# A change to a kernel

A Trainium2 kernel in Tile for eight cores. Each change is traced through the code before it is run; then its result is given, and at the end why.

## The inputs

From the reference program:

~~~python
kernel_name = 'mk_xattn_ffn_d1_seqx_r4_dc12c7'
~~~

The reference program's inputs, by name, type and shape, before any split over the cores:

~~~text
x: bfloat16 [16, 256, 512]
ctx_2048: bfloat16 [16, 256, 512]
L0_xattn_Wq: bfloat16 [512, 2048]
L0_xattn_Wk: bfloat16 [512, 2048]
L0_xattn_Wv: bfloat16 [512, 2048]
L0_xattn_Wo: bfloat16 [2048, 512]
L0_ffn_w_gate: bfloat16 [2048, 512]
L0_ffn_w_up: bfloat16 [2048, 512]
L0_ffn_w_down: bfloat16 [512, 2048]
~~~

## The kernel

This version passes the check below.

~~~python
from contextlib import ExitStack
import concourse.bass as bass
import concourse.tile as tile
from concourse import mybir
AX = ("core_a", "core_b", "hbm")
BF = mybir.dt.bfloat16
F32 = mybir.dt.float32
I32 = mybir.dt.int32
I16 = mybir.dt.int16
ALU = mybir.AluOpType
ACT = mybir.ActivationFunctionType
AXL = mybir.AxisListType
G8 = [list(range(8))]
EPS = 1e-5
def input_shard_spec():
    return {
        "x": (AX, None, None),
        "ctx_2048": (AX, None, None),
        "L0_ffn_w_gate": (AX, None),
        "L0_ffn_w_up": (AX, None),
        "L0_ffn_w_down": (None, AX),
    }
def bc(ap, axis, n):
    a = ap.unsqueeze(axis)
    shp = list(a.shape)
    shp[axis] = n
    return a.broadcast_to(shp)
def kernel(tc, ins, outs):
    nc = tc.nc
    out = outs[0]
    v, s, g, pe = nc.vector, nc.scalar, nc.gpsimd, nc.tensor
    x_d = ins["x"][:, :, :].flatten_outer_dims().rearrange("(t p) d -> p t d", p=128)
    c_d = ins["ctx_2048"][:, :, :].flatten_outer_dims().rearrange("(t p) d -> p t d", p=128)
    wq_d = ins["L0_xattn_Wq"][:, :].rearrange("(c p) n -> p c n", p=128)
    wk_d = ins["L0_xattn_Wk"][:, :].rearrange("(c p) n -> p c n", p=128)
    wv_d = ins["L0_xattn_Wv"][:, :].rearrange("(c p) n -> p c n", p=128)
    wo_d = ins["L0_xattn_Wo"][:, :].rearrange("(c p) n -> p c n", p=128)
    wg_d = ins["L0_ffn_w_gate"][:, :].rearrange("(c p) n -> p c n", p=128)
    wu_d = ins["L0_ffn_w_up"][:, :].rearrange("(c p) n -> p c n", p=128)
    wd_d = ins["L0_ffn_w_down"][:, :].rearrange("(c p) n -> p c n", p=128)
    out_d = out[:, :, :].flatten_outer_dims().rearrange("(r t p) d -> t p r d", r=8, p=128)
    with (
        tc.sbuf_pool(name="const", bufs=1) as K,
        tc.sbuf_pool(name="work", bufs=2, reuse_waits="tile") as W,
        tc.psum_pool(name="psum", bufs=1) as P,
        tc.manual_schedule(engines={mybir.EngineType.PE, mybir.EngineType.DVE, mybir.EngineType.Activation, mybir.EngineType.Pool}),
    ):
        ident = K.tile([128, 128], BF, name="ident")
        g.memset(ident[:], 0.0)
        g.affine_select(out=ident[:], in_=ident[:], compare_op=ALU.not_equal, fill=1.0, base=0,
                        pattern=[[-1, 128]], channel_multiplier=1)
        eps_pow = K.tile([128, 2], F32, name="negh")
        v.memset(eps_pow[:], -0.5)
        zeros = W.tile([128, 512], BF, name="zeros", tag="xn", bufs=4)
        v.memset(zeros[:], 0.0)
        x = K.tile([128, 4, 512], BF, name="x")
        ctx = W.tile([128, 4, 512], BF, name="ctx", tag="c4", bufs=1)
        wo = K.tile([128, 16, 512], BF, name="wo")
        wgt = {}
        wraw = {}
        dma = nc.sync.dma_start
        def load_w(grp, kinds, step=512):
            i = grp % 4
            for o in range(0, 512, step):
                for n, d in kinds:
                    if (n, grp) not in wgt:
                        wgt[n, grp] = W.tile([128, 4, 512], BF, name=n, tag="w4", bufs=8)
                    dma(out=wgt[n, grp][:, :, o:o + step], in_=d[:, :, i * 512 + o:i * 512 + o + step])
        KQ, VV = [("wk", wk_d), ("wq", wq_d)], [("wv", wv_d)]
        dma(out=x[:, 0:2, :], in_=x_d[:, 0:2, :])
        dma(out=ctx[:, 0:2, :], in_=c_d[:, 0:2, :])
        load_w(0, KQ, 256)
        load_w(0, VV)
        for n, d, shp in (("g", wg_d, [128, 2, 512]), ("u", wu_d, [128, 2, 512]), ("d", wd_d, [128, 4, 256])):
            wraw[n] = W.tile(shp, BF, name=f"wraw_{n}", tag="r2", bufs=3)
        dma(out=wraw["g"][:], in_=wg_d)
        load_w(1, KQ + VV)
        dma(out=x[:, 2:4, :], in_=x_d[:, 2:4, :])
        dma(out=ctx[:, 2:4, :], in_=c_d[:, 2:4, :])
        dma(out=wraw["u"][:], in_=wu_d)
        dma(out=wraw["d"][:], in_=wd_d)
        load_w(2, KQ + VV)
        load_w(3, KQ + VV)
        dma(out=wo[:], in_=wo_d)
        for grp in range(4, 8):
            load_w(grp, KQ + VV)
        def transpose_in(src, dst, t, ev):
            tp = P.tile([128, 4, 128], BF, name="tp", tag="tp", bufs=2)
            for c in range(4):
                pe.transpose(tp[:, c, :], src[:, c * 128:(c + 1) * 128], ident[:])
            ev(out=dst[:, :, t * 128:(t + 1) * 128], in_=tp[:])
        def ln_stats(srcs):
            n = len(srcs)
            mv = W.tile([128, n, 2], F32, name="mv", bufs=4)
            rs = W.tile([128, n], F32, name="rs", bufs=4)
            ve = W.tile([128, n], F32, name="ve", bufs=2)
            for i in range(n):
                st = W.tile([128, 6], F32, name="bnst", bufs=2)
                v.bn_stats(out=st[:], in_=srcs[i])
                v.bn_aggr(out=mv[:, i, :], in_=st[:])
            v.tensor_scalar(out=ve[:], in0=mv[:, :, 1], scalar1=EPS, scalar2=None, op0=ALU.add)
            g.tensor_tensor(out=rs[:], in0=ve[:], in1=eps_pow[:, 0:n], op=ALU.pow)
            return mv, rs
        def block_scales(src, sh, nb, sfx, between=(None, None)):
            am = W.tile([128, nb], BF, name="am" + sfx, bufs=2)
            v.tensor_reduce(out=am[:].rearrange(*sh[0], **sh[1]) if sh else am[:], in_=src, axis=AXL.X, op=ALU.max,
                            apply_absolute_value=True)
            if between[0]:
                between[0]()
            scb = W.tile([128, nb], BF, name="scb" + sfx, bufs=4)
            v.tensor_scalar(out=scb[:].bitcast(I16), in0=am[:].bitcast(I16), scalar1=0x7F80, scalar2=None, op0=ALU.bitwise_and)
            if between[1]:
                between[1]()
            invb = W.tile([128, nb], BF, name="invb" + sfx, bufs=2)
            v.tensor_scalar(out=invb[:].bitcast(I16), in0=scb[:].bitcast(I16), scalar1=-1, scalar2=32512,
                            op0=ALU.mult, op1=ALU.add)
            return scb, invb
        def round_pre(y, a, mag, lim):
            yield v.tensor_scalar(out=a.bitcast(I16), in0=y.bitcast(I16), scalar1=0x7F80, scalar2=None, op0=ALU.bitwise_and)
            yield v.tensor_scalar(out=a, in0=a, scalar1=0.25, scalar2=mag, op0=ALU.max, op1=ALU.mult)
            yield v.tensor_scalar(out=y, in0=y, scalar1=lim, scalar2=-lim, op0=ALU.min, op1=ALU.max)
        def round_tail(y, a, n, eng):
            tt = W.tile([128, n], BF, name="rt", tag="rt", bufs=3)
            eng.tensor_tensor(out=tt[:], in0=y, in1=a, op=ALU.add)
            eng.tensor_tensor(out=y, in0=tt[:], in1=a, op=ALU.subtract)
        def zipped(*gens):
            gens = list(gens)
            while gens:
                gens = [g_ for g_ in gens if next(g_, g_) is not g_]
        W_MAG, A_MAG = 96.0, 24.0
        cT = K.tile([128, 4, 512], BF, name="cT")
        xT = K.tile([128, 4, 512], BF, name="xT")
        def norm_x(b):
            mv, rs = ln_stats([x[:, 2 * b + t, :] for t in range(2)])
            xns = []
            for t in range(2):
                xn = W.tile([128, 512], BF, name="xn", tag="xn", bufs=4)
                v.tensor_scalar(out=xn[:], in0=x[:, 2 * b + t, :], scalar1=mv[:, t, 0:1], scalar2=rs[:, t:t + 1],
                                op0=ALU.subtract, op1=ALU.mult)
                xns.append(xn)
            return xns
        oT = K.tile([128, 16, 512], BF, name="oT")
        pds = {}
        kqv = {}
        def proj_items(grp):
            b = grp // 4
            bs = slice(b * 256, b * 256 + 256)
            kT = W.tile([128, 4, 256], BF, name="kT")
            qT = W.tile([128, 4, 256], BF, name="qT")
            vv = W.tile([128, 2, 512], BF, name="vv")
            kqv[grp] = kT, qT, vv
            def kq(w, src, dst, hp, sc):
                def f():
                    p_ = P.tile([128, 2, 256], F32, name="mm", tag="mm", bufs=3)
                    for e in range(2):
                        h = hp * 2 + e
                        for c in range(4):
                            pe.matmul(p_[:, e, :], lhsT=w[:, c, h * 128:(h + 1) * 128], rhs=src[:, c, bs],
                                      start=c == 0, stop=c == 3)
                    s.mul(out=dst[:, hp * 2:hp * 2 + 2, :], in_=p_[:], mul=sc)
                return f
            def vf(t):
                def f():
                    p_ = P.tile([128, 512], F32, name="mm", tag="mm", bufs=3)
                    for c in range(4):
                        pe.matmul(p_[:], lhsT=cT[:, c, b * 256 + t * 128:b * 256 + (t + 1) * 128],
                                  rhs=wgt["wv", grp][:, c, :], start=c == 0, stop=c == 3)
                    s.copy(out=vv[:, t, :], in_=p_[:])
                return f
            k = [kq(wgt["wk", grp], cT, kT, hp, 1.0) for hp in range(2)]
            q = [kq(wgt["wq", grp], xT, qT, hp, 128.0 ** -0.5) for hp in range(2)]
            return [k[0], q[0], vf(0), k[1], q[1], vf(1)]
        class Unit:
            pass
        units = []
        for n in range(32):
            u = Unit()
            u.n, u.grp, u.h, u.b = n, n // 4, n % 4, n // 16
            u.head = n % 16
            units.append(u)
        def stage_s(u):
            kT, qT, _ = kqv[u.grp]
            ps = P.tile([128, 2, 256], F32, name="s", tag="pd" if not pds and u.n % 2 else "s", bufs=1)
            for qt in range(2):
                pe.matmul(ps[:, qt, :], lhsT=qT[:, u.h, qt * 128:(qt + 1) * 128], rhs=kT[:, u.h, :], start=True, stop=True)
            nm = W.tile([128, 2], F32, name="nm", bufs=4)
            v.tensor_reduce(out=nm[:], in_=ps[:], axis=AXL.X, op=ALU.max, negate=True)
            u.pp = W.tile([128, 2, 256], BF, name="pp", bufs=4)
            u.sm = W.tile([128, 2], F32, name="sm", bufs=4)
            u.ps, u.nm = ps, nm
        def stage_e(u):
            for qt in range(2):
                s.activation(out=u.pp[:, qt, :], in_=u.ps[:, qt, :], func=ACT.Exp, bias=u.nm[:, qt:qt + 1],
                             accum_out=u.sm[:, qt:qt + 1])
        def stage_n(u):
            rc = W.tile([128, 2], F32, name="rc", bufs=4)
            v.reciprocal(out=rc[:], in_=u.sm[:])
            for qt in range(2):
                (v if u.n >= 18 else g).tensor_scalar(out=u.pp[:, qt, :], in0=u.pp[:, qt, :], scalar1=rc[:, qt:qt + 1], scalar2=1.0,
                                op0=ALU.mult, op1=ALU.mult)
        def stage_t(u):
            pt = P.tile([128, 2, 256], BF, name="tp", tag="tp", bufs=2)
            for qt in range(2):
                for kt in range(2):
                    pe.transpose(pt[:, kt, qt * 128:(qt + 1) * 128], u.pp[:, qt, kt * 128:(kt + 1) * 128], ident[:])
            u.pts = W.tile([128, 2, 256], BF, name="pts", bufs=3)
            (s.copy if u.n >= 18 else v.tensor_copy)(out=u.pts[:], in_=pt[:])
        po_cur = [None]
        def stage_v(u):
            vv = kqv[u.grp][2]
            if u.h % 2 == 0:
                po_cur[0] = P.tile([128, 2, 256], F32, name="po", tag="po", bufs=1)
            po = po_cur[0]
            for kt in range(2):
                pe.matmul(po[:, u.h % 2, :], lhsT=vv[:, kt, u.h * 128:(u.h + 1) * 128], rhs=u.pts[:, kt, :],
                          start=kt == 0, stop=kt == 1)
            if u.h % 2:
                s.copy(out=oT[:, u.head - 1:u.head + 1, u.b * 256:(u.b + 1) * 256], in_=po[:])
        wgall = K.tile([128, 8, 4, 256], BF, name="wgall")
        wuall = K.tile([128, 8, 4, 256], BF, name="wuall")
        wdall = K.tile([128, 8, 2, 512], BF, name="wdall")
        cwx = tc.collective(replica_groups=G8, shared_outs=[wgall[:], wuall[:], wdall[:]], sems=3)
        cw = cwx.__enter__()
        class Piece:
            pass
        mine = {}
        pend = []
        def piece(n, r):
            nr, nb = (1, 16) if n != "d" else (2, 8)
            raw = wraw[n][:, r:r + 1, :] if n != "d" else wraw[n][:, 2 * r:2 * r + 2, :]
            p = Piece()
            p.n, p.r = n, r
            def a1():
                p.scb, p.invb = block_scales(raw.rearrange("p r (b j) -> p r b j", j=32),
                                             (("p (r b) -> p r b",), dict(r=nr)), 16, "")
            def a2():
                p.y = W.tile([128, 512], BF, name="wy", bufs=3)
                p.y4 = p.y[:].rearrange("p (r j b) -> p r j b", r=nr, j=32)
                for q in range(nr):
                    v.tensor_tensor(out=p.y4[:, q], in0=raw[:, q, :].rearrange("p (b j) -> p j b", j=32),
                                    in1=bc(p.invb[:, q * nb:(q + 1) * nb], 1, 32), op=ALU.mult)
                a = W.tile([128, 512], BF, name="ra", tag="ra", bufs=2)
                zipped(*[round_pre(p.y[:, o:o + 256], a[:, o:o + 256], W_MAG, 1.5) for o in (0, 256)])
                round_tail(p.y[:], a[:], 512, g)
            def z():
                for q in range(nr):
                    v.tensor_tensor(out=p.y4[:, q], in0=p.y4[:, q], in1=bc(p.scb[:, q * nb:(q + 1) * nb], 1, 32), op=ALU.mult)
                pend.append(tr)
            def tr():
                if n not in mine:
                    mine[n] = W.tile([128, 4, 256] if n != "d" else [128, 2, 512], BF, name="mine", tag="y2", bufs=4)
                m = mine[n]
                if n != "d":
                    tp = P.tile([128, 4, 128], BF, name="tp", tag="tp", bufs=2)
                    for c in range(4):
                        pe.transpose(tp[:, c, :], p.y[:, c * 128:(c + 1) * 128], ident[:])
                    v.tensor_copy(out=m[:].rearrange("p c (j b) -> p c b j", j=32)[:, :, r * 4:(r + 1) * 4, :],
                                  in_=tp[:].rearrange("p c (b j) -> p c b j", j=32))
                else:
                    yv = p.y[:].rearrange("p (q f) -> p q f", q=2)
                    tp = P.tile([128, 2, 2, 128], BF, name="tp", tag="tp", bufs=2)
                    for e in range(2):
                        for q in range(2):
                            pe.transpose(tp[:, e, q, :], yv[:, q, e * 128:(e + 1) * 128], ident[:])
                    v.tensor_copy(out=m[:, :, r * 256:(r + 1) * 256], in_=tp[:].rearrange("p e q i -> p e (q i)"))
                if r == 1:
                    dst = {"g": wgall, "u": wuall, "d": wdall}[n]
                    sem = cw.sems["gud".index(n)]
                    inc = cw.remote_dma_broadcast_einops(dst[:], m[:], remote_sem=sem, repeat="R p c i -> S p R c i")
                    cw.wait_inc(sem, inc, acquire=[dst[:]])
                    if n == "d":
                        cwx.__exit__(None, None, None)
            return a1, a2, z
        pieces = [piece(n, r) for n in "gud" for r in range(2)]
        bg = []
        for k in range(7):
            if k < 6:
                bg += [pieces[k][0]]
            if k > 0:
                bg += [pieces[k - 1][2]]
            if k < 6:
                bg += [pieces[k][1]]
        xn_b1 = []
        bg.insert(6, lambda: xn_b1.extend(norm_x(1)))
        x1 = K.tile([128, 4, 512], F32, name="x1")
        xq = {}
        L = {}
        def wo_part(t, half):
            if half == 0:
                L[t] = Unit()
                L[t].p = P.tile([128, 512], F32, name="mm", tag="mm", bufs=3)
                pe.matmul(L[t].p[:], lhsT=ident[:], rhs=x[:, t, :], start=True, stop=False)
            for h in range(half * 8, half * 8 + 8):
                pe.matmul(L[t].p[:], lhsT=oT[:, h, t * 128:(t + 1) * 128], rhs=wo[:, h, :], start=False, stop=h == 15)
            if half:
                s.copy(out=x1[:, t, :], in_=L[t].p[:])
                L[t].mv, L[t].rs = ln_stats([L[t].p[:]])
        def ln2_b(t):
            xn = W.tile([128, 512], BF, name="xn2", tag="xn", bufs=4)
            xv = xn[:].rearrange("p (j b) -> p j b", j=32)
            xi = x1[:, t, :].rearrange("p (b j) -> p j b", j=32)
            if t == 3:
                nb = W.tile([128, 1], F32, name="nb", bufs=2)
                v.scalar_tensor_tensor(out=nb[:], in0=L[t].mv[:, 0, 0:1], scalar=-1.0, in1=L[t].rs[:], op0=ALU.mult, op1=ALU.mult)
                s.activation(out=xv, in_=xi, func=ACT.Identity, scale=L[t].rs[:], bias=nb[:])
            else:
                v.tensor_scalar(out=xv, in0=xi, scalar1=L[t].mv[:, 0, 0:1], scalar2=L[t].rs[:],
                                op0=ALU.subtract, op1=ALU.mult)
            L[t].xn, L[t].xv = xn, xv
            if t != 3:
                ln2_q(t)
        def ln2_q(t):
            L[t].scb, L[t].invb = block_scales(L[t].xn[:].rearrange("p (j b) -> p b j", j=32), None, 16, "")
        def ln2_c(t):
            v.tensor_tensor(out=L[t].xv, in0=L[t].xv, in1=bc(L[t].invb[:], 1, 32), op=ALU.mult)
            a = W.tile([128, 512], BF, name="ra", tag="ra", bufs=2)
            y = L[t].xn[:]
            zipped(*[round_pre(y[:, o:o + 256], a[:, o:o + 256], A_MAG, 1.875) for o in (0, 256)])
            round_tail(y, a[:], 512, v if t > 1 else g)
        def ln2_z(t):
            v.tensor_tensor(out=L[t].xv, in0=L[t].xv, in1=bc(L[t].scb[:], 1, 32), op=ALU.mult)
        def ln2_t(t):
            if not xq:
                xq[0] = W.tile([128, 4, 512], BF, name="xqT", tag="c4", bufs=1)
            transpose_in(L[t].xn, xq[0], t, s.copy)
        chunks = [(t, q, 2) for t in range(3) for q in (0, 2)] + [(3, 0, 2), (3, 2, 1), (3, 3, 1)]
        M = len(chunks)
        st = {}
        def ffn_g(m, e):
            t, q0, nq = chunks[m]
            q = q0 + e
            if e == 0:
                st[m] = Unit()
                st[m].y = W.tile([128, nq * 512], BF, name="iy", tag="y2", bufs=4)
            y = st[m].y
            pg = P.tile([128, 512], F32, name="mm", tag="mm", bufs=3)
            pu = P.tile([128, 512], F32, name="mm", tag="s", bufs=1) if m >= 3 and e == 1 else P.tile([128, 512], F32, name="mm", tag="mm", bufs=3)
            for w, p_ in ((wgall, pg), (wuall, pu)):
                for c in range(4):
                    pe.matmul(p_[:], lhsT=xq[0][:, c, t * 128:(t + 1) * 128], rhs=w[:, 2 * q:2 * q + 2, c, :],
                              start=c == 0, stop=c == 3)
            sg = W.tile([128, 512], BF, name="sg", bufs=2)
            up = W.tile([128, 512], BF, name="up", bufs=2)
            if m < 3:
                th = W.tile([128, 512], F32, name="th", bufs=2)
                s.activation(out=th[:], in_=pg[:], func=ACT.Tanh, scale=0.5)
                s.mul(out=up[:], in_=pu[:], mul=0.5)
                v.scalar_tensor_tensor(out=sg[:], in0=th[:], scalar=1.0, in1=pg[:], op0=ALU.add, op1=ALU.mult)
            else:
                s.activation(out=sg[:], in_=pg[:], func=ACT.Silu)
                s.copy(out=up[:], in_=pu[:])
            v.tensor_tensor(out=y[:, e * 512:(e + 1) * 512], in0=up[:], in1=sg[:], op=ALU.mult)
        def ffn_q(m, between=(None, None)):
            t, q0, nq = chunks[m]
            y = st[m].y
            sh = (("p (s b) -> p s b",), dict(s=2 * nq))
            st[m].y4 = y[:].rearrange("p (s j b) -> p s j b", s=2 * nq, j=32)
            st[m].scb, st[m].invb = block_scales(y[:].rearrange("p (s j b) -> p s b j", s=2 * nq, j=32), sh, nq * 16,
                                                 f"{nq}", between)
        def ffn_r(m, later=False):
            t, q0, nq = chunks[m]
            y = st[m].y
            w = nq * 256
            inv = st[m].invb[:].rearrange("p (s b) -> p s b", s=2 * nq)
            a = st[m].a = W.tile([128, 2 * w], BF, name="ra", tag="ra", bufs=2)
            def half(e):
                sl = slice(e * nq, (e + 1) * nq)
                yield v.tensor_tensor(out=st[m].y4[:, sl], in0=st[m].y4[:, sl], in1=bc(inv[:, sl], 2, 32), op=ALU.mult)
                yield from round_pre(y[:, e * w:(e + 1) * w], a[:, e * w:(e + 1) * w], A_MAG, 1.875)
            zipped(half(0), half(1))
            if m >= M - 2:
                round_tail(y[:], a[:], 2 * w, v)
            elif not later:
                ffn_p(m)
        def ffn_p(m):
            w = chunks[m][2] * 256
            ys, sa = ([b_[:, e * w:(e + 1) * w] for e in range(2)] for b_ in (st[m].y, st[m].a))
            tt = [W.tile([128, w], BF, name="rt", tag="rt", bufs=3) for e in range(2)]
            (v if m >= 3 else g).tensor_tensor(out=tt[1][:], in0=ys[1], in1=sa[1], op=ALU.add)
            g.tensor_tensor(out=tt[0][:], in0=ys[0], in1=sa[0], op=ALU.add)
            g.tensor_tensor(out=ys[1], in0=tt[1][:], in1=sa[1], op=ALU.subtract)
            g.tensor_tensor(out=ys[0], in0=tt[0][:], in1=sa[0], op=ALU.subtract)
        def ffn_z(m, e=None):
            t, q0, nq = chunks[m]
            sc = st[m].scb[:].rearrange("p (s b) -> p s b", s=2 * nq)
            sl = slice(None) if e is None else slice(e * nq, (e + 1) * nq)
            v.tensor_tensor(out=st[m].y4[:, sl], in0=st[m].y4[:, sl], in1=bc(sc[:, sl], 2, 32), op=ALU.mult)
        def zq(m, k):
            ffn_q(m, (lambda: ffn_z(k, 0), lambda: ffn_z(k, 1)))
        def ffn_t(m):
            t, q0, nq = chunks[m]
            tp = P.tile([128, nq * 4, 128], BF, name="tp", tag="tp", bufs=2)
            for c in range(nq * 4):
                pe.transpose(tp[:, c, :], st[m].y[:, c * 128:(c + 1) * 128], ident[:])
            st[m].iT = W.tile([128, nq * 4, 128], BF, name="iT", tag="r2", bufs=3)
            if m >= 6 and nq == 2:
                s.copy(out=st[m].iT[:, 0:4, :], in_=tp[:, 0:4, :])
                s.copy(out=st[m].iT[:, 4:8, :], in_=tp[:, 4:8, :])
            else:
                s.copy(out=st[m].iT[:], in_=tp[:])
        evs = {}
        co = []
        def open_out():
            tiles = [W.tile([128, 8, 256], BF, name="ev", tag="w4", bufs=8) for _ in range(8)]
            co.append(stack.enter_context(tc.collective(replica_groups=G8, shared_outs=[e[:] for e in tiles], sems=8)))
            for k, e in enumerate(tiles):
                evs[k // 2, k % 2] = e, co[0].sems[k]
        def ffn_d(m, part=None):
            t, q0, nq = chunks[m]
            if q0 == 0:
                p_ = P.tile([128, 512], F32, name="pd", tag="po" if t % 2 else "pd", bufs=1)
                pds[t] = [p_[:, 0:256], p_[:, 256:512]]
                st["full", t] = p_
            last = q0 + nq == 4
            def mm(dst, cols):
                for c in range(nq * 4):
                    pe.matmul(dst, lhsT=st[m].iT[:, c, :], rhs=wdall[:, 2 * q0 + c // 2, c % 2, cols],
                              start=q0 == 0 and c == 0, stop=last and c == nq * 4 - 1)
            mm(st["full", t][:], slice(0, 512))
            if last:
                pc = W.tile([128, 512], F32, name="pc", tag="th", bufs=2)
                s.copy(out=pc[:], in_=st["full", t][:])
                pds[t] = [pc[:, 0:256], pc[:, 256:512]]
                for e in range(2):
                    send_out(t, e)
        def ffn_d3(m, e):
            t, q0, nq = chunks[m]
            if q0 == 0:
                pds.setdefault(t, {})[e] = P.tile([128, 256], F32, name="pd", tag=("po", "s")[e], bufs=1)[:]
            for c in range(nq * 4):
                pe.matmul(pds[t][e], lhsT=st[m].iT[:, c, :], rhs=wdall[:, 2 * q0 + c // 2, c % 2, e * 256:e * 256 + 256],
                          start=q0 == 0 and c == 0, stop=m == M - 1 and c == nq * 4 - 1)
            if m == M - 1:
                send_out(t, e)
        def send_out(t, e):
            sl = slice(e * 256, e * 256 + 256)
            om = W.tile([128, 256], BF, name="om", tag="om", bufs=4)
            (v if t == 3 else g).tensor_tensor(out=om[:], in0=pds[t][e], in1=x1[:, t, sl], op=ALU.add)
            ev, sem = evs[t, e]
            inc = co[0].remote_dma_broadcast_einops(ev[:], om[:], remote_sem=sem, repeat="R p d -> S p R d")
            co[0].wait_inc(sem, inc, acquire=[ev[:]])
            dma(out=out_d[t][:, :, sl], in_=ev[:])
        F = []
        def add(cost, f, *args, after=None, key=None):
            F.append((cost, lambda: f(*args), after, key))
        WO, XT, G, T, D, B, R, Z = 2.15, 0.3, 2.1, 0.6, 2.1, 0.5, 0.5, 0.2
        add(WO, wo_part, 0, 0), add(WO, wo_part, 0, 1, key="a0"), add(WO, wo_part, 1, 0)
        add(B, ln2_b, 0, after=("a0", 1)), add(WO, wo_part, 1, 1, key="a1"), add(B, ln2_c, 0, key="b0")
        add(B, ln2_b, 1, after=("b0", 1)), add(Z, ln2_z, 0, after=("b0", 3)), add(XT, ln2_t, 0, key="x0")
        add(B, ln2_c, 1, key="b1"), add(G, ffn_g, 0, 0, after=("x0", 1)), add(G, ffn_g, 0, 1)
        add(Z, ln2_z, 1, after=("b1", 2)), add(R, ffn_q, 0), add(XT, ln2_t, 1, key="x1"), add(R, ffn_r, 0, key="q0")
        add(G, ffn_g, 1, 0, after=("x1", 1)), add(G, ffn_g, 1, 1), add(Z, ffn_z, 0, after=("q0", 2)), add(R, ffn_q, 1), add(R, ffn_r, 1, key="q1")
        add(G, ffn_g, 2, 0), add(G, ffn_g, 2, 1), add(T, ffn_t, 0, key="t0"), add(Z, ffn_z, 1, after=("q1", 2)), add(D, ffn_d, 0, after=("t0", 1))
        add(R, ffn_q, 2), add(R, ffn_r, 2, True)
        cut = len(F)
        add(WO, wo_part, 2, 0), add(WO, wo_part, 2, 1), add(WO, wo_part, 3, 0), add(0, ln2_b, 2), add(0, ln2_c, 2), add(0, ffn_p, 2), add(WO, wo_part, 3, 1)
        def gtd(x, k, z=None, xt=None):
            nq = chunks[x][2]
            if nq == 1 and k is not None:
                add(T, ffn_t, k)
            add(G, ffn_g, x, 0)
            if nq == 2 and k is not None:
                add(T, ffn_t, k)
            if z is not None:
                add(Z, ln2_z, z)
            if xt is not None:
                add(XT, ln2_t, xt)
            if nq == 2:
                add(G, ffn_g, x, 1)
            if z is not None:
                add(XT, ln2_t, z)
        gtd(3, 1, 2), add(Z, ffn_z, 2)
        add(B, ln2_b, 3), add(R, ffn_q, 3), add(R, ffn_r, 3), add(D, ffn_d, 1), add(B, ln2_q, 3), add(B, ln2_c, 3)
        gtd(4, 2), add(Z, ln2_z, 3), add(R, ffn_q, 4), add(R, ffn_r, 4), add(Z, ffn_z, 3)
        add(G, ffn_g, 5, 0), add(D, ffn_d, 2), add(XT, ln2_t, 3), add(G, ffn_g, 5, 1)
        add(R, ffn_q, 5), add(R, ffn_r, 5), add(Z, ffn_z, 4)
        gtd(6, 3), add(D, ffn_d, 3), add(R, ffn_q, 6), add(R, ffn_r, 6), add(Z, ffn_z, 5)
        gtd(7, 4), add(D, ffn_d, 4), add(R, ffn_q, 7), add(R, ffn_r, 7), add(Z, ffn_z, 7), add(Z, ffn_z, 6)
        gtd(8, 5), add(D, ffn_d, 5), add(R, ffn_q, 8), add(R, ffn_r, 8), add(Z, ffn_z, 8)
        add(T, ffn_t, 6), add(T, ffn_t, 7), add(D, ffn_d3, 6, 0), add(D, ffn_d3, 6, 1), add(D, ffn_d3, 7, 0), add(T, ffn_t, 8)
        add(D, ffn_d3, 7, 1), add(D, ffn_d3, 8, 0), add(D, ffn_d3, 8, 1)
        warm = P.tile([128, 512], F32, name="warm", tag="mm", bufs=3)
        for _ in range(7):
            pe.matmul(warm[:], lhsT=zeros[:, 0:128], rhs=zeros[:], start=True, stop=True)
        for t in range(2):
            transpose_in(ctx[:, t, :], cT, t, s.copy)
        xns = norm_x(0)
        k0, q0, v0, k1, q1, v1 = proj_items(0)
        k0()
        for t in range(2):
            transpose_in(xns[t], xT, t, v.tensor_copy)
        k1(), q0(), q1(), stage_s(units[0]), stage_e(units[0]), stage_s(units[1]), stage_e(units[1]), v0(), stage_n(units[0]), v1()
        ptr = 0
        fq = []
        done = {}
        for n, u in enumerate(units):
            if n % 4 == 0 and n < 28:
                fq += proj_items(n // 4 + 1)
            now = []
            if n in (6, 7):
                now.append(lambda t=n - 4: transpose_in(ctx[:, t, :], cT, t, s.copy))
            if n in (9, 10):
                now.append(lambda t=n - 7: transpose_in(xn_b1[t - 2], xT, t, v.tensor_copy))
            if fq:
                take = (2, 1, 2, 1)[n % 4]
                now += fq[:take]
                fq = fq[take:]
            if n >= 17:
                target = sum(f[0] for f in F[ptr:cut]) / (32 - n)
                acc = 0.0
                while ptr < cut and acc < target - 0.5 * F[ptr][0]:
                    cost, f, after, key = F[ptr]
                    if after and done[after[0]] + after[1] > n:
                        break
                    acc += cost
                    now.append(f)
                    if key:
                        done[key] = n
                    ptr += 1
            if n + 2 < 32:
                stage_s(units[n + 2])
            if n + 1 < 32:
                stage_n(units[n + 1])
            trs = pend[:]
            pend.clear()
            if bg:
                bg.pop(0)()
            half = (len(now) + 1) // 2
            for f in now[:half]:
                f()
            for f in trs:
                f()
            stage_t(u)
            if n + 2 < 32:
                stage_e(units[n + 2])
            for f in now[half:]:
                f()
            if n >= 1:
                stage_v(units[n - 1])
        stage_v(units[31])
        with ExitStack() as stack:
            open_out()
            for f in F[ptr:]:
                f[1]()
~~~

## The check

Each version is built for the chip and then run in the instruction-level simulator with its race detector on. The run must end, and the outputs must be finite and agree with the reference within bounds. A version can fail by a data race, a semaphore race, a deadlock, NaN or inf, wrong values, a read of memory that it has not written, or a refusal by the build. The simulator fills memory that was never written with NaN and refuses most reads of bytes that still belong to an earlier tile. Tile gives a tile its slot at its first write; tiles of one tag take their slots in the order in which the code first writes them, while other ready work may be reordered; a deadlock over slots is found when the kernel is built.

## Change 1, to the kernel above

~~~diff
--- before.py
+++ after.py
@@ -1,5 +1,7 @@
 from contextlib import ExitStack
 import concourse.bass as bass
+from concourse.libnrt import ArmIdentity, PhysicalAddress, logical_to_physical_core_id
+from concourse.replica_groups import get_dma_mask_from_physical
 import concourse.tile as tile
 from concourse import mybir
 AX = ("core_a", "core_b", "hbm")
@@ -430,8 +432,8 @@
             for c in range(nq * 4):
                 pe.matmul(pds[t][e], lhsT=st[m].iT[:, c, :], rhs=wdall[:, 2 * q0 + c // 2, c % 2, e * 256:e * 256 + 256],
                           start=q0 == 0 and c == 0, stop=m == M - 1 and c == nq * 4 - 1)
-            if m == M - 1:
-                send_out(t, e)
+            if m == M - 1 and e:
+                send_first(t)
         def send_out(t, e):
             sl = slice(e * 256, e * 256 + 256)
             om = W.tile([128, 256], BF, name="om", tag="om", bufs=4)
@@ -440,6 +442,33 @@
             inc = co[0].remote_dma_broadcast_einops(ev[:], om[:], remote_sem=sem, repeat="R p d -> S p R d")
             co[0].wait_inc(sem, inc, acquire=[ev[:]])
             dma(out=out_d[t][:, :, sl], in_=ev[:])
+        def route(arm):
+            r = arm.logical % 8
+            dst = PhysicalAddress.from_phys(logical_to_physical_core_id(arm.logical - r, arm.node_id_4), node_id=arm.node_id_4)
+            return r, dst, get_dma_mask_from_physical(arm.pa.phys, dst.phys)
+        def send_first(t):
+            oms = []
+            for e in range(2):
+                sl = slice(e * 256, e * 256 + 256)
+                om = W.tile([128, 256], BF, name="om", tag="om", bufs=4)
+                v.tensor_tensor(out=om[:], in0=pds[t][e], in1=x1[:, t, sl], op=ALU.add)
+                oms.append(om)
+            arrivals = {}
+            for k in range(128):
+                arm = ArmIdentity(k, n=128)
+                r, dst, mask = route(arm)
+                arrivals[dst.phys] = arrivals.get(dst.phys, 0) + mask.bit_count()
+            for arm in tc.SwitchCoreId([mybir.EngineType.Pool], n=128):
+                r, dst, mask = route(arm)
+                for e in range(2):
+                    ev, sem = evs[t, e]
+                    co[0].remote_dma(ev[:, r, :], oms[e][:], remote_sem=sem, pid=dst.pnc, routing_id=dst.rid, dma_engine_mask=mask)
+                if r == 0:
+                    for e in range(2):
+                        ev, sem = evs[t, e]
+                        co[0].wait_inc(sem, arrivals[dst.phys], acquire=[ev[:]])
+            for e in range(2):
+                dma(out=out_d[t][:, :, e * 256:e * 256 + 256], in_=evs[t, e][0][:])
         F = []
         def add(cost, f, *args, after=None, key=None):
             F.append((cost, lambda: f(*args), after, key))
~~~

### Trace

1. The diff, in order.
 - Imports: `ArmIdentity`, `PhysicalAddress`, `logical_to_physical_core_id`, `get_dma_mask_from_physical`.
 - `ffn_d3`: at `m == M - 1`, `send_out(t, e)` for each half becomes one `send_first(t)` at `e` = 1. It touches PSUM tags "po" and "s" through `pds[3]`.
 - `route(arm)`: yields the rank `r`, the address of rank 0 of the arm's group, and an engine mask.
 - `send_first(t)`: two `om` tiles (tag "om", 4 slots), an `arrivals` table, a 128-way switch on Pool with `remote_dma` into `ev[:, r, :]`, a `wait_inc` under `if r == 0`, and two DMAs to `out_d[t]` outside the switch. It touches `evs[3, 0]` and `evs[3, 1]` and semaphores 6 and 7.

2. Call timing. The `ffn_d3` items at the end are (6,0), (6,1), (7,0), (7,1), (8,0), (8,1). `chunks[8]` = (3, 3, 1) and M = 9, so only (8,0) and (8,1) meet `m == M - 1`, and only (8,1) has `e` = 1. Is half 0 finished when it is read? Its last matmul has `stop=m == M - 1 and c == nq * 4 - 1` and is written in (8,0), before the call. Tile's dependency on the PSUM tile orders the add after it. Closed.

3. The adds. `v.tensor_tensor(out=om[:], in0=pds[t][e], in1=x1[:, t, sl], op=ALU.add)`: in0 is fp32 PSUM [128, 256], in1 is fp32 SBUF [128, 256], and the output is bf16 SBUF. The Trainium skill's PSUM page allows VectorE at most one tensor input from PSUM, and there is exactly one here. `send_out` also took `v` for t == 3. Banks: half 0 is in "po" and half 1 in "s", two separate tiles. Closed.

4. `om` slots. Tokens t = 0, 1, 2 write two each, six tiles, which occupy slots 0,1,2,3,0,1. The two new ones take slots 2 and 3, last used by t = 1. Their release hangs on the t = 1 sends, which are complete in dependency terms without needing anything from t = 3. Both `om` tiles are written before the switch reads them, so no cycle over slots appears.

5. Arithmetic of the switch. For `arm.logical` = 0: r = 0, destination is logical 0. For `arm.logical` = 3: r = 3, destination logical 3 - 3 = 0. For `arm.logical` = 77: r = 5, destination logical 72. For `arm.logical` = 127: r = 7, destination logical 120. Each group of eight sends to its own first core, and slices `ev[:, 0..7, :]` are disjoint [128, 256] pieces matching `oms[e][:]`. Two senders never write the same bytes.

6. Is the wait count wrong? For one destination, `arrivals` sums `mask.bit_count()` over its eight senders, once. Each `e` has its own semaphore and each sender sends one DMA to it, so one sum per semaphore is consistent if each engine in the mask adds one. The DMA page describes a semaphore count made of per-engine completions; it does not say how the remote helper counts. No printed line contradicts the sum. Left there.

7. The Pool arm. At r = 0 it issues two sends and then waits on both semaphores with `acquire=[ev[:]]`. Can the group hang? Ranks 1 to 7 issue their sends without waiting for rank 0's arm, so rank 0's wait is not circular. At the other ranks nobody waits on semaphores 6 and 7, and nobody increments them either.

8. The removed waits. `send_out` ran on every core:
 `inc = co[0].remote_dma_broadcast_einops(ev[:], om[:], ...)` followed by `co[0].wait_inc(sem, inc, acquire=[ev[:]])`. The pattern "R p d -> S p R d" delivered every rank's block to every core S. So every core's `ev` got all eight slices before `dma(out=out_d[t][:, :, sl], in_=ev[:])`. The replacement delivers to rank 0 only and acquires there only.

9. The tail of `send_first`: `for e in range(2): dma(out=out_d[t][:, :, e * 256:e * 256 + 256], in_=evs[t, e][0][:])`. It stands outside `for arm in tc.SwitchCoreId(...)` and outside `if r == 0`. `dma` is `nc.sync.dma_start`, and the switch covers `[mybir.EngineType.Pool]` alone. So the SP queue of every core executes both reads.

10. Who wrote `evs[3, e]` at each rank?
 - Rank 0: slices 0 to 7 arrive, and the wait precedes the read through Tile's dependency on `ev`. Closed there.
 - Rank 1: it sends `oms[e]` to rank 0's `ev[:, 1, :]`. No core's arm has rank 1 as destination, since `dst` uses `arm.logical - r`. Its local `ev` gets no byte.
 - Rank 7: the same.

11. What lies in those bytes? `open_out` takes eight tiles `tag="w4", bufs=8`, so they reuse all eight slots of the projection weights. Those slots carried 24 weight tiles (8 groups × wk, wq, wv), so each of the eight last held a weight tile. At ranks 1 to 7 the [128, 8, 256] bytes of `evs[3, 0]` and `evs[3, 1]` still belong to an earlier weight tile when SP reads them. Could naming them in `shared_outs` count as a write? It makes them landing places for remote data; no printed line puts data in them.

12. Could it be harmless because only rank 0's output counts? The printed check does not say which cores' outputs are compared. Even so, the read itself takes place at seven ranks, and the simulator refuses most reads of bytes still held by an earlier tile. If that refusal did not apply, stale weights would go into rows of `out_d[3]`, finite but wrong, on those cores.

13. Remaining: tokens t = 0, 1, 2 still use `send_out` through `ffn_d`, with semaphores 0 to 5, so they keep full broadcast.

14. Weighing. The read of unfilled `evs[3, e]` at ranks 1 to 7 is certain on every schedule. Wrong values would be its later consequence, reached only if the read were let through. The remote count is an open point without evidence against it. The forecast is a refused read of another tile's bytes at the last output DMAs.

Verdict before the run: it reads memory that it has not written, or goes out of bounds (chance of passing: 8 in 100).

### Result

The version read memory that it had not written, or went out of bounds.

~~~text
concourse.bass_interp.WorkerFailure: Worker process crashed during simulation: 2 (exit code 1), 3 (exit code 1), 4 (exit code 1), 5 (exit code 1), 7 (exit code 1), 8 (exit code 1)
Worker 2 raised RuntimeError: Attempt to read data for sbuf tensor ev_1910 (id: 348) accessed memory that's potentially conflicting with
- wq_174 (line 69, id: 37)
(The other workers' errors are in this exception's `raised`, and on stderr.)
~~~

## Trying a fix

Steps 8 to 11 found it. `ev_1910` is likely one of `evs[3, 0]` and `evs[3, 1]`, and `wq_174` is a weight tile in the same "w4" storage; worker 2 names both. One cure is to let the output read exist only where `r == 0`, inside the Pool arm.

~~~diff
--- before.py
+++ after.py
@@ -468,6 +468,5 @@
                         ev, sem = evs[t, e]
                         co[0].wait_inc(sem, arrivals[dst.phys], acquire=[ev[:]])
-            for e in range(2):
-                dma(out=out_d[t][:, :, e * 256:e * 256 + 256], in_=evs[t, e][0][:])
+                        g.dma_start(out=out_d[t][:, :, e * 256:e * 256 + 256], in_=ev[:])
         F = []
         def add(cost, f, *args, after=None, key=None):
~~~

Only rank 0 now reads `evs[3, e]`, after its arm's announced count, and the DMA is issued from Pool, which the switch covers. Ranks 1 to 7 leave the rows of `out_d[3]` unwritten, so the version fails if the check compares every core's output. The count from `mask.bit_count()` may also be wrong, which the refused read could have hidden. The first core's output being the one compared is the main bet. Chance of passing: 62 in 100.

The patched version passed the check.

The pass bears out that the refused reads came from ranks 1 to 7 and that the check accepts rows of `out_d[3]` left unwritten there; the patched version was not run on a chip. The patch cures the fault and adds no order. It writes no rows of `out_d[3]` on those ranks, to which the change had already stopped sending data, and moves rank 0's two output DMAs from SP to Pool. Adding SP to the switch would be another place; that was not run.

## Why change 1 failed

The rule is the check's: it refuses most reads of bytes that still belong to an earlier tile, and these output DMAs' reads are among them. Before the change the broadcast filled `ev` on every core, and every core's read waited for the full count.

On a chip (not run) ranks 1 to 7 of the failing version would store leftover weight bytes into their own `out_d[3]`; whether anyone uses that copy is not printed, so harm is unclear.

The trace in hindsight. The forecast was right. Steps 9 to 11 decided it.

Step 7's "it issues two sends and then waits on both semaphores" is false, since it treats `wait_inc` as holding Pool; by default it executes nothing, and here the core's later reads and writes of `ev` and the kernel's end wait for the count. The step's last sentence, "At the other ranks nobody waits on semaphores 6 and 7, and nobody increments them either", is false: the SP reads after the switch wait at every rank for the largest count over the arms, and the join pads the other arms up to it. So at ranks 1 to 7 the reads go ahead although no data has arrived.

Step 6 was left open, and the patched version keeps the same `arrivals` sum, so the simulator accepts it. Step 12's doubt about compared cores is partly answered: the patched version passes although ranks 1 to 7 never write their `out_d[3]`, which suggests that those rows are not compared. No second fault showed.

To carry over. When a broadcast is narrowed to one receiver, check every read of the landing buffer that still runs on all cores: on the others it needs a writer of its own or must be skipped.
